# A change to a kernel

A Trainium2 kernel in raw Bass. Each change is traced through the code before it is run; then its result is given, and at the end why.

## The inputs

From the reference program:

~~~python
kernel_name = 'mk_macaron_d1_jaxref_r8_fdc081'
_drawn_inputs = setup_inputs
def setup_inputs(seed: int=0):
    np.random.seed(seed)
    _w = jnp.asarray
    def _L0_attn_setup():
        import jax, jax.numpy as jnp
        import numpy as np
        EMBED_DIM = 128
        NUM_HEADS = 16
        HEAD_DIM = EMBED_DIM // NUM_HEADS
        MASKED = True
        key = jax.random.key(seed)
        ks = jax.random.split(key, 9)
        B, S, E = (4, 256, EMBED_DIM)
        sc = 1.0 / np.sqrt(E)
        return {'x': jax.random.normal(ks[0], (B, S, E), jnp.float32), 'wq': jax.random.normal(ks[1], (E, E), jnp.float32) * sc, 'bq': jax.random.normal(ks[2], (E,), jnp.float32) * 0.02, 'wk': jax.random.normal(ks[3], (E, E), jnp.float32) * sc, 'bk': jax.random.normal(ks[4], (E,), jnp.float32) * 0.02, 'wv': jax.random.normal(ks[5], (E, E), jnp.float32) * sc, 'bv': jax.random.normal(ks[6], (E,), jnp.float32) * 0.02, 'wo': jax.random.normal(ks[7], (E, E), jnp.float32) * sc, 'bo': jax.random.normal(ks[8], (E,), jnp.float32) * 0.02}
    _L0_attn_in = _L0_attn_setup()
    def _L0_ffn_setup():
        import jax, jax.numpy as jnp
        import numpy as np
        N_EXP = 8
        TOP_K = 2
        CAPACITY_FACTOR = 1.25
        key = jax.random.key(seed)
        ks = jax.random.split(key, 5)
        B, T, D = (4, 128, 128)
        H = 4 * D
        E = N_EXP
        x = jax.random.normal(ks[0], (B, T, D), jnp.float32)
        gate_w = jax.random.normal(ks[1], (D, E), jnp.float32) * 0.02
        c_fc = jax.random.normal(ks[2], (E, D, H), jnp.float32) * 0.02
        fc_bias = jnp.zeros((E, 1, H), jnp.float32)
        c_proj = jax.random.normal(ks[3], (E, H, D), jnp.float32) * 0.02
        proj_bias = jnp.zeros((E, 1, D), jnp.float32)
        return dict(x=x, gate_w=gate_w, c_fc=c_fc, fc_bias=fc_bias, c_proj=c_proj, proj_bias=proj_bias)
    _L0_ffn_in = _L0_ffn_setup()
    _d = {'L0_attn_x': _L0_attn_in['x'], 'L0_attn_wq': _L0_attn_in['wq'], 'L0_attn_bq': _L0_attn_in['bq'], 'L0_attn_wk': _L0_attn_in['wk'], 'L0_attn_bk': _L0_attn_in['bk'], 'L0_attn_wv': _L0_attn_in['wv'], 'L0_attn_bv': _L0_attn_in['bv'], 'L0_attn_wo': _L0_attn_in['wo'], 'L0_attn_bo': _L0_attn_in['bo'], 'L0_ffn_gate_w': _L0_ffn_in['gate_w'], 'L0_ffn_c_fc': _L0_ffn_in['c_fc'], 'L0_ffn_fc_bias': _L0_ffn_in['fc_bias'], 'L0_ffn_c_proj': _L0_ffn_in['c_proj'], 'L0_ffn_proj_bias': _L0_ffn_in['proj_bias']}
    _x0 = _d['L0_attn_x']
    _d['L0_attn_x'] = jax.random.normal(jax.random.fold_in(jax.random.key(seed), 1), (4, 1024, 128), dtype=_x0.dtype)
    del _x0
    return _d
def setup_inputs(seed=0):
    import zlib
    import numpy as np
    out = dict(_drawn_inputs(seed))
    spreads = {'L0_ffn_fc_bias': (0.0, 0.452), 'L0_ffn_proj_bias': (0.0, 0.1)}
    factors = {'L0_attn_bq': 8.0, 'L0_attn_bk': 8.0, 'L0_attn_bo': 2.694}
    for name, (base, spread) in spreads.items():
        noise = np.random.default_rng([zlib.crc32(name.encode()), seed]).standard_normal(out[name].shape)
        drawn = base * np.exp(spread * noise) if base else spread * noise
        out[name] = jnp.asarray(drawn.astype(out[name].dtype))
    for name, factor in factors.items():
        out[name] = (out[name] * factor).astype(out[name].dtype)
    return out
~~~

## The kernel

This version passes the check below. Parts that the changes do not touch are left out, as marked.

~~~python
import concourse.bass as bass
from concourse import mybir
from contextlib import ExitStack
def macaron_block_kernel(nc, x, wq, bq, wk, bk, wv, bv, wo, bo, gate_w, c_fc, fc_bias, c_proj, proj_bias, out):
    f32, bf16, i32 = mybir.dt.float32, mybir.dt.bfloat16, mybir.dt.int32
    ALU, ACT, AX = mybir.AluOpType, mybir.ActivationFunctionType, mybir.AxisListType
    P = 128
    B, S, D = x.shape
    N = B * S
    E, _, F = c_fc.shape
    FB = F // P
    T = S // P
    NT = N // P
    NH, DH = 16, D // 16
    TOPK = 2
    CAP = int(1.25 * N * TOPK / E)
    CT = CAP // P
    EPS = 1e-5
    NEG = -3.0e38
    ROW = D + 4
    C_ID, C_P0, C_P1 = D, D + 1, D + 2
    SKIP = 1.0e6
    HS = 4
    NG = NH // HS
# ... lines 25 to 30 stand in the diff
    UNITS = [(1, k) for k in range(T)] + [(0, k) for k in range(T // 2)]
    NU = len(UNITS)
    UNITS_LAST = UNITS[T:] + UNITS[:T]
    def units_of(last):
        return UNITS_LAST if last else UNITS
    def second_from(last):
        return T // 2 if last else T
    def unit_queries(u, last=False):
        hf, kb = units_of(last)[u]
        q0 = max(hf * HALF, kb * P)
        return q0, (hf + 1) * HALF - q0
    MASKED = [u for u in range(NU) if UNITS[u][1] * P >= UNITS[u][0] * HALF]
    MASKED_LAST = [u for u in range(NU) if UNITS_LAST[u][1] * P >= UNITS_LAST[u][0] * HALF]
    def masked_of(last):
        return MASKED_LAST if last else MASKED
    HB = T // 2
    M_COLS = 10
    M_DIAG = 6
# ... lines 49 to 54 left out
        for _, segs, row, col in full:
            for pair in range(2):
                MUNITS.append((hf, pair, segs, row, col, False))
        for segs, row, col in ends:
# ... lines 59 to 77 left out
    SLOT = {use: i % 3 for i, use in enumerate(RING)}
# ... lines 79 to 113 left out
    PRO = ["x_t0", "q0", "k0", "v0", "x_t1", "q1", "k1", "v1", ("max1", 0)]
    FIRST_USES, MID_USES, LAST_USES = bank_uses(True, False), bank_uses(False, False), bank_uses(False, True)
# ... lines 116 to 123 left out
    q_stack = nc.dram_tensor("q_stack", [B * NH * KS, S], bf16, kind="Internal").ap()
    k_stack = nc.dram_tensor("k_stack", [B * NH * KS, S], bf16, kind="Internal").ap()
    max_rows = nc.dram_tensor("max_rows", [2 * 3 * HS, HALF], bf16, kind="Internal").ap()
    whole = ExitStack()
    with whole:
# ... lines 129 to 132 left out
        def sem(name):
            return whole.enter_context(nc.semaphore(name))
        sb = maker(whole)
        two_banks = [whole.enter_context(nc.psum_tensor(f"banks{i}", [P, 2, 512], f32)) for i in range(4)]
        bank = [two_banks[i // 2][:, i % 2, :] for i in range(8)]
        ident = sb("ident", [P, P])
        identb = sb("identb", [P, P], bf16)
        before = sb("before", [P, P], bf16)
# ... lines 141 to 146 left out
        tok_id = sb("tok_id", [P, T])
        slot_of = sb("slot_of", [P, CT])
        sign = sb("sign", [P, T, TOPK])
        slot0 = sb("slot0", [P, T, TOPK])
        taken = sb("taken", [P, TOPK, E])
        firsts = sb("firsts", [P, E])
        seconds = sb("seconds", [P, E])
        total = sb("total", [P, E])
        is_first = sb("is_first", [P, E, CT])
        is_used = sb("is_used", [P, E, CT])
        window = sb("window", [P, E], i32)
        y_row = sb("y_row", [P, NT + T, TOPK], i32)
        y_w = sb("y_w", [P, NT, TOPK])
        e_base = sb("e_base", [P, E])
        iota_i = sb("iota_i", [P, 64], i32)
        iota_w = sb("iota_w", [P, P + E * CT], i32)
        wqT, wkT, wvT, woT = (sb(n, [P, P]) for n in ("wqT", "wkT", "wvT", "woT"))
        bq_c, bk_c = sb("bq_c", [P, 1]), sb("bk_c", [P, 1])
# ... lines 165 to 170 stand in the diff
        stat = sb("stat", [P, T, 6])
        mv = sb("mv", [P, T, 2])
        var_e = sb("var_e", [P, T])
        rstd = sb("rstd", [P, T])
        neg_mean = sb("neg_mean", [P, T])
        shift = sb("shift", [P, T])
        xT = sb("xT", [P, S])
        lg = sb("lg", [P, T, E])
        lg2 = sb("lg2", [P, T, E])
        eq = sb("eq", [P, T, E])
        cand = sb("cand", [P, T, E])
        top = sb("top", [P, T, TOPK])
        chosen = sb("chosen", [P, T, TOPK])
        hot = sb("hot", [P, T, TOPK, E], bf16)
        gap = sb("gap", [P, T])
        eg = sb("eg", [P, T])
        es = sb("es", [P, T])
        ranks = sb("ranks", [P, T, TOPK, E])
# ... lines 189 to 192 left out
        scattered = [sem("scattered")]
        rows_free = sem("rows_free")
        r_stat, r_rstd, r_shift, r_rows, r_hot, r_exp, r_idx, r_chain = (
            sem(n) for n in ("r_stat", "r_rstd", "r_shift", "r_rows", "r_hot", "r_exp", "r_idx", "r_chain"))
        passed = sem("passed")
# ... lines 198 to 211 left out
        class Steps:
            def __init__(self, eng, s, base, total):
                self.eng, self.s, self.base, self.total, self.k = eng, s, base, total, 0
            def __call__(self, ins):
                ins.then_inc(self.s, 1)
                self.k += 1
                self.eng.wait_ge(self.s, self.base + self.k)
# ... lines 219 to 226 left out
        def router_moments(dve, base):
            wait_apart(dve, r_chain, base + 1)
# ... lines 229 to 231 left out
            dve.wait_ge(r_chain, base + 2)
# ... lines 233 to 260 left out
        def router_top2(dve, lb, base, evac, evac_n):
            step = Steps(dve, r_chain, base, ROUTER_STEPS - 2)
# ... lines 263 to 267 left out
            def one_hot(l, k):
                wide = top[:, :, k:k + 1].broadcast_to([P, T, E])
# ... lines 270 to 272 left out
                return nc.vector.tensor_tensor(hot[:, :, k, :], place[:], chosen[:, :, k:k + 1].broadcast_to([P, T, E]),
# ... lines 274 to 276 left out
        def router_second(step):
            def one_hot(l, k):
                wide = top[:, :, k:k + 1].broadcast_to([P, T, E])
# ... lines 280 to 282 left out
                return nc.vector.tensor_tensor(hot[:, :, k, :], place[:], chosen[:, :, k:k + 1].broadcast_to([P, T, E]),
                                               ALU.is_equal)
            step(nc.vector.scalar_tensor_tensor(lg2[:], hot[:, :, 0, :], NEG, lg[:], ALU.mult, ALU.add))
# ... lines 286 to 301 left out
        def router_rank(rb, evac, step):
            W = TOPK * E
            tk = taken[:].rearrange("p k e -> p (k e)")
            step(nc.vector.tensor_tensor(ranks[:].rearrange("p t k e -> p t (k e)"),
                                         rb[:, 0:T * W].rearrange("p (t w) -> p t w", w=W),
                                         tk[:, None, :].broadcast_to([P, T, W]), ALU.add))
# ... lines 308 to 313 left out
        def router_places(step):
            nc.vector.tensor_scalar(over[:], rank[:], float(CAP), SKIP, ALU.is_ge, ALU.mult)
# ... lines 316 to 333 left out
        def router_windows(dve, s, at):
# ... lines 335 to 339 left out
            nc.vector.tensor_tensor(is_first[:], slot_of[:, None, :].broadcast_to([P, E, CT]),
                                    firsts[:, :, None].broadcast_to([P, E, CT]), ALU.is_lt).then_inc(s, 1)
            dve.wait_ge(s, at + 2)
            nc.vector.tensor_tensor(is_used[:], slot_of[:, None, :].broadcast_to([P, E, CT]),
                                    total[:, :, None].broadcast_to([P, E, CT]), ALU.is_lt).then_inc(s, 1)
# ... lines 345 to 349 left out
        def experts(tag, dest):
            rows_ld = [sem(f"rows_ld{tag}{i}") for i in range(2)]
            w_ld = [sem(f"w_ld{tag}{i}") for i in range(2)]
            t_full, t_evac, h_full, h_done, y_full, y_done, y_ready, added, e_chain = (
                sem(f"{n}{tag}") for n in ("t_full", "t_evac", "h_full", "h_done", "y_full", "y_done", "y_ready",
                                           "added", "e_chain"))
            with ExitStack() as part:
# ... lines 357 to 372 left out
                def _(sp):
# ... lines 374 to 378 left out
                    def load_weights(e, q):
# ... lines 380 to 384 left out
                        sp.dma_start(bpj[q][:], proj_bias.rearrange("e o d -> (e o) d")[bass.ds(e, 1), :]
                                     .broadcast_to([P, D])).then_inc(w_ld[q], 16)
# ... lines 387 to 444 left out
                def _(act):
                    def gelus(h, q):
                        e = 2 * h + q
                        for cc, (t0, n) in enumerate(CHUNKS):
# ... lines 449 to 459 left out
                def _(dve):
# ... lines 461 to 484 left out
                    def weighted(e, q, cc):
# ... lines 486 to 490 left out
                        nc.vector.tensor_tensor(y, y_bank[par][:, 0:n * P].rearrange("p (t d) -> p t d", d=D),
                                                bpj[q][:, None, :].broadcast_to([P, n, D]), ALU.add).then_inc(y_done, 1)
                        dve.wait_ge(y_done, c + 1)
                        nc.vector.tensor_tensor(y, y, pw[:, t0:t0 + n, None].broadcast_to([P, n, D]),
# ... lines 495 to 514 left out
                def _(pool):
                    def send(h, q):
                        e = 2 * h + q
                        wait_apart(pool, added, e * CT * 16)
                        for cc, (t0, n) in enumerate(CHUNKS):
                            wait_apart(pool, y_ready, NC * e + cc + 1)
                            for t in range(t0, t0 + n):
                                nc.gpsimd.indirect_dma_start(
                                    dest, bass.IndirectOffsetOnAxis(ap=ids[q][:, t:t + 1], axis=0), ys[q][:, t, :],
                                    None, bounds_check=N - 1, oob_is_err=False, compute_op=ALU.add).then_inc(added, 16)
                    pairs(nc.gpsimd, E // 2, send)
                    wait_apart(pool, added, E * CT * 16)
        U = NT // 2
        SLOTS = E * CT
        W = TOPK * E
        s_w, s_gate, s_zero = (sem(n) for n in ("s_w", "s_gate", "s_zero"))
        s_iota, s_const, s_cdve, s_wt = (sem(n) for n in ("s_iota", "s_const", "s_cdve", "s_wt"))
        x_ld = [sem(f"x_ld{i}") for i in range(B)]
        (x_stat, x_mom, x_pow, x_rstd, xt_full, xt_evac, lg_full, lg_done, hot_ok, gap_ok, exp_ok, rk_full, place_ok,
         a_eq, a_num, b_hot, table_full, slot_ok, d_chain) = (
            sem(n) for n in ("x_stat", "x_mom", "x_pow", "x_rstd", "xt_full", "xt_evac", "lg_full", "lg_done", "hot_ok",
                             "gap_ok", "exp_ok", "rk_full", "place_ok", "a_eq", "a_num", "b_hot", "table_full", "slot_ok",
                             "d_chain"))
        got = [[sem(f"got{i}{g}") for g in range(NC)] for i in range(2)]
# ... lines 539 to 545 stand in the diff
            sb1 = maker(part)
            wraw = sb1("wraw", [P, 4, P])
            braw = sb1("braw", [E * FB, P])
            xin = [sb1(f"xin{i}", [P, T, D]) for i in range(B)]
            xrow = [sb1(f"xrow{i}", [P, T, D]) for i in range(B)]
            xT1 = [sb1(f"xT1{i}", [P, S]) for i in range(2)]
            st1 = sb1("st1", [P, NT, 6])
            mv1 = sb1("mv1", [P, NT, 2])
            var1, rs1, nm1, sh1 = (sb1(n, [P, NT]) for n in ("var1", "rs1", "nm1", "sh1"))
            place1 = sb1("place1", [P, U, E])
            lgs, lgs2, eqs, cands = (sb1(n, [P, U, E]) for n in ("lgs", "lgs2", "eqs", "cands"))
            top1, chosen1, rank1, pos1 = (sb1(n, [P, NT, TOPK]) for n in ("top1", "chosen1", "rank1", "pos1"))
            hot1 = sb1("hot1", [P, NT, TOPK, E], bf16)
            gap1, eg1, es1, pr1, p21, fsel = (sb1(n, [P, NT]) for n in ("gap1", "eg1", "es1", "pr1", "p21", "fsel"))
            rks = sb1("rks", [P, U, W])
            fs1 = sb1("fs1", [P, NT, E])
            taken1 = [sb1(f"taken1{i}", [P, W]) for i in range(3)]
            over1 = sb1("over1", [P, U, TOPK])
# ... lines 564 to 591 left out
            def _(sp):
# ... lines 593 to 595 left out
                def load_weights(e):
# ... lines 597 to 600 left out
                    sp.dma_start(b_dn[q][:], proj_bias[e].broadcast_to([P, D])).then_inc(w1_ld[q], 16)
# ... lines 602 to 608 left out
                for e in range(E):
# ... lines 610 to 613 left out
                    for cc, (t0, n) in enumerate(CHUNKS):
# ... lines 615 to 624 left out
            def _(pool):
                nc.gpsimd.iota(iota_i[:, 0:CT], pattern=[[P, CT]], base=0, channel_multiplier=1)
                nc.gpsimd.iota(iota_i[:, 32:32 + T], pattern=[[P, T]], base=0, channel_multiplier=1)
                nc.gpsimd.iota(iota_i[:, 48:48 + E], pattern=[[-1, E]], base=E, channel_multiplier=0)
                nc.gpsimd.iota(iota_w[:, 0:P], pattern=[[1, P]], base=0, channel_multiplier=0)
                nc.gpsimd.iota(iota_w[:, P:P + SLOTS], pattern=[[1, SLOTS]], base=-SLOTS, channel_multiplier=0
                               ).then_inc(s_iota, 1)
                wait_apart(pool, s_cdve, 1)
                for tile_ in (ident, identb):
                    nc.gpsimd.affine_select(out=tile_[:], in_=tile_[:], compare_op=ALU.not_equal, fill=1.0, base=0,
                                            pattern=[[-1, P]], channel_multiplier=1).then_inc(s_const, 1)
                nc.gpsimd.affine_select(out=before[:], in_=before[:], compare_op=ALU.is_gt, fill=0.0, base=0,
                                        pattern=[[1, P]], channel_multiplier=-1).then_inc(s_const, 1)
                for b in range(B):
                    ts = slice(b * T, b * T + T)
                    pool.wait_ge(x_mom, b + 1)
                    nc.gpsimd.tensor_tensor(rs1[:, ts], var1[:, ts], half_neg[:], ALU.pow).then_inc(x_pow, 1)
                    pool.wait_ge(x_pow, b + 1)
# ... lines 643 to 648 stand in the diff
                    q = e % 2
                    wait(pool, tr_full, NC * (e - 1))
                    if e > 0:
                        pool.wait_ge(up_full, FB * (NC * (e - 1) + (2 if e == 1 else 1)))
                    for g, (t0, n) in enumerate(CHUNKS):
                        for t in range(t0, t0 + n):
                            nc.gpsimd.indirect_dma_start(
                                xe[q][:, t, :], None, xn_rows[:, :],
                                bass.IndirectOffsetOnAxis(ap=slot_tok[:, e * CT + t:e * CT + t + 1], axis=0),
                                bounds_check=N - 1, oob_is_err=False).then_inc(got[q][g], 16)
                for q in range(2):
                    for g, (t0, n) in enumerate(CHUNKS):
                        pool.wait_ge(got[q][g], 16 * n * E // 2)
            @block.vector
            def _(dve):
# ... lines 664 to 669 stand in the diff
                nc.vector.memset(taken1[0][:], 0.0)
                nc.vector.memset(zero[:], 0.0).then_inc(s_zero, 1)
                dve.wait_ge(s_const, 1)
                nc.vector.tensor_scalar(centre[:], ident[:], -1.0 / D, None, ALU.add).then_inc(gate_ok, 1)
                def stats(b):
                    dve.wait_ge(x_ld[b], 16)
                    for t in range(T):
                        i = nc.vector.bn_stats(st1[:, b * T + t, :], xin[b][:, t, :])
                    i.then_inc(x_stat, 1)
                    dve.wait_ge(x_stat, 2 * b + 1)
                    for t in range(T):
                        i = nc.vector.bn_aggr(mv1[:, b * T + t, :], st1[:, b * T + t, :])
                    i.then_inc(x_stat, 1)
                    dve.wait_ge(x_stat, 2 * b + 2)
                    ts = slice(b * T, b * T + T)
                    nc.vector.tensor_scalar(nm1[:, ts], mv1[:, ts, 0], -1.0, None, ALU.mult)
                    nc.vector.tensor_scalar(var1[:, ts], mv1[:, ts, 1], EPS, None, ALU.add).then_inc(x_mom, 1)
                for b in range(2):
# ... lines 688 to 698 left out
                nc.vector.tensor_copy(place[:], iota_i[:, None, 48:48 + E].broadcast_to([P, T, E]))
                nc.vector.tensor_copy(place1[:], iota_i[:, None, 48:48 + E].broadcast_to([P, U, E]))
# ... lines 701 to 709 left out
                def choose(c):
                    ts = slice(c * U, c * U + U)
# ... lines 712 to 716 left out
                    def one_hot(l, k):
                        step(nc.vector.tensor_tensor(eqs[:], l[:], top1[:, ts, k:k + 1].broadcast_to([P, U, E]),
# ... lines 719 to 721 left out
                        return nc.vector.tensor_tensor(hot1[:, ts, k, :], place1[:], chosen1[:, ts, k:k + 1]
                                                       .broadcast_to([P, U, E]), ALU.is_equal)
                    step(one_hot(lgs, 0))
                    step(nc.vector.scalar_tensor_tensor(lgs2[:], hot1[:, ts, 0, :], NEG, lgs[:], ALU.mult, ALU.add))
# ... lines 726 to 728 left out
                def rank(c):
                    ts = slice(c * U, c * U + U)
                    dve.wait_ge(rk_full, c + 1)
                    nc.vector.tensor_tensor(taken1[c + 1][:], taken1[c][:], rk_bank[c][:, U * W:U * W + W], ALU.add)
                    step(nc.vector.tensor_tensor(rks[:], rk_bank[c][:, 0:U * W].rearrange("p (t w) -> p t w", w=W),
                                                 taken1[c][:, None, :].broadcast_to([P, U, W]), ALU.add))
# ... lines 735 to 737 left out
                    nc.vector.tensor_scalar(over1[:], rank1[:, ts, :], float(CAP), SKIP, ALU.is_ge, ALU.mult)
# ... lines 739 to 747 left out
                def one_hots(c):
                    nc.vector.tensor_tensor(a_one[c][:], iota_high[:, None, None, :].broadcast_to([P, U, TOPK, SLOTS]),
                                            high_b[:, :, :, None].broadcast_to([P, U, TOPK, SLOTS]),
# ... lines 751 to 769 left out
                for n, w in enumerate((wqT, wkT, wvT, woT)):
# ... lines 771 to 773 left out
                step(nc.vector.tensor_tensor(is_first[:], slot_of[:, None, :].broadcast_to([P, E, CT]),
                                             firsts[:, :, None].broadcast_to([P, E, CT]), ALU.is_lt))
                dve.wait_ge(table_full, 2)
                wide = is_first[:].rearrange("p e t -> p (e t)")[:, None, :].broadcast_to([P, 2, SLOTS])
# ... lines 778 to 784 left out
                step(nc.vector.tensor_tensor(fs1[:], hot1[:, :, 1, :], firsts[:, None, :].broadcast_to([P, NT, E]), ALU.mult))
                step(nc.vector.tensor_reduce(fsel[:], fs1[:], AX.X, ALU.add))
                step(nc.vector.tensor_tensor(fsel[:], pos1[:, :, 1], fsel[:], ALU.is_ge))
# ... lines 788 to 807 left out
                def biased(e, q, use, cc):
# ... lines 809 to 813 left out
                    nc.vector.tensor_tensor(ye[q][:, t0:t0 + n, :], y_bank[(cc + NC * q) % 2][:, 0:n * P]
                                            .rearrange("p (t d) -> p t d", d=D),
                                            b_dn[q][:, None, :].broadcast_to([P, n, D]), ALU.add).then_inc(dn_done, 1)
# ... lines 817 to 835 left out
            def _(act):
                act.dma_start(gate[:], gate_w).then_inc(s_gate, 16)
                for n, w in enumerate((wq, wk, wv, wo)):
# ... lines 839 to 842 left out
                act.dma_start(bv_r[:], bv.rearrange("(o n) -> o n", o=1).broadcast_to([P, D])).then_inc(s_w, 16)
                act.dma_start(bo_r[:], bo.rearrange("(o n) -> o n", o=1).broadcast_to([P, D])).then_inc(s_w, 16)
# ... lines 845 to 856 left out
                act.wait_ge(gate_mm, 1)
                nc.scalar.copy(gate_c[:], bank[6][:, 424:424 + E]).then_inc(gate_ok, 1)
# ... lines 859 to 874 left out
                def gelus(h, q):
                    e = 2 * h + q
                    for cc, (t0, n) in enumerate(CHUNKS):
# ... lines 878 to 888 left out
            def _(pe):
# ... lines 890 to 898 left out
                def logits1(b):
                    if b == 0:
                        pe.wait_ge(gate_ok, 2)
# ... lines 902 to 927 left out
                pe.wait_ge(gate_ok, 1)
                nc.tensor.matmul(bank[6][:, 424:424 + E], centre[:], gate[:], start=True, stop=True).then_inc(gate_mm, 1)
# ... lines 930 to 997 left out
        m_full, m_done, s_full, e_done, masked, pv_done, o_done, c_full, c_evac, parts_ok, v_copied = (
            sem(n) for n in ("m_full", "m_done", "s_full", "e_done", "masked", "pv_done", "o_done", "c_full", "c_evac",
                             "parts_ok", "v_copied"))
        qa_ld = [sem(f"qa_ld{i}") for i in range(2)]
        qb_ld = [sem(f"qb_ld{i}") for i in range(2)]
        kp_ld = [sem(f"kp_ld{i}") for i in range(NG)]
        max_ld = [[sem(f"max_ld{hf}{i}") for i in range(2)] for hf in range(2)]
        max_st, x1_ld, x2_ld, x2_st, x2_bias, stack_st = (
            sem(n) for n in ("max_st", "x1_ld", "x2_ld", "x2_st", "x2_bias", "stack_st"))
        n_stat, n_rstd, n_done, n_chain, part_one, rest_ok, split_ok, cleared, p_chain, v_ones, ctx_chain, win2 = (
            sem(n) for n in ("n_stat", "n_rstd", "n_done", "n_chain", "part_one", "rest_ok", "split_ok", "cleared",
                             "p_chain", "v_ones", "ctx_chain", "win2"))
        half_ok, r_num, n_pow = (sem(n) for n in ("half_ok", "r_num", "n_pow"))
        l_mom, l_var, l_rstd, l_rows, l_hot, l_exp, l_idx = (
            sem(n) for n in ("l_mom", "l_var", "l_rstd", "l_rows", "l_hot", "l_exp", "l_idx"))
        l_chain = [sem(f"l_chain{i}") for i in range(2)]
        f_chain, f_var, f_rstd, f_norm, stack0_st = (sem(n) for n in ("f_chain", "f_var", "f_rstd", "f_norm", "stack0_st"))
        y_got = [sem(f"y_got{i}") for i in range(2)]
        y_scaled, y_first, x1_ok, x1_st, y_ix = (sem(n) for n in ("y_scaled", "y_first", "x1_ok", "x1_st", "y_ix"))
        with ExitStack() as part:
            sba = maker(part)
            qa = [sba(f"qa{i}", [P, HS // 2, S], bf16) for i in range(2)]
            qb = [sba(f"qb{i}", [P, HS // 2, S], bf16) for i in range(2)]
            kp = [sba(f"kp{i}", [P, HS // 2, S], bf16) for i in range(NG)]
            pt = [sba(f"pt{i}", [P, HS, 512]) for i in range(PTS)]
            v_all = sba("v_all", [P, B * T, NH, DH + 1])
            vs = [sba(f"vs{i}", [P, T, HS, VW]) for i in range(2)]
# ... lines 1025 to 1041 left out
            m_blk = [sba(f"m_blk{i}", [P, HS, HB, M_COLS]) for i in range(2)]
            m_of = [sba(f"m_of{i}", [P, HS, T // 2]) for i in range(2)]
            m_neg = sba("m_neg", [P, HS, T // 2])
            m_parts = [sba(f"m_parts{i}", [P, 3, HS, T // 2], bf16) for i in range(2)]
            MR = 3 * HS * T // 2
            m_rows = [sba(f"m_rows{i}", [MR, P], bf16) for i in range(2)]
            recip = sba("recip", [P, T // 2, HS])
            block = part.enter_context(nc.Block())
            ring, o_bank, c_bank = two_banks[0:3], bank[6], bank[7]
            m_bank = c_bank.bitcast(bf16)
            PRO_BANK = {name: bank[i] for i, name in enumerate(PRO[:8])}
            class Batch:
                def __init__(self, b, kind):
# ... lines 1055 to 1057 left out
                    if self.first:
                        base = len(PRO)
                    else:
                        base = len(PRO) + len(FIRST_USES) + (b - 1) * len(MID_USES)
                    self.at = {name: base + i for i, name in enumerate(uses)}
            pro_at = {name: i for i, name in enumerate(PRO)}
            tail_at = {name: TAIL_AT + i for i, name in enumerate(TAIL)}
# ... lines 1065 to 1079 left out
            STORES = 2 * (KS // DH) * 16
            @block.sync
            def _(sp):
                def load_stack(dst, stack, b, g, done):
                    src = stack[bass.ds(b * NH * KS + g * HS * KS, HS * KS), :].rearrange("(i s r) n -> s r i n", s=2, r=KS)
                    for s in range(2):
                        sp.dma_start(dst(s), src[s]).then_inc(done, 16)
                def load_q(dst, b, g, done):
                    load_stack(lambda s: dst[64 * s:64 * s + KS], q_stack, b, g, done)
                def load_k(b, g):
                    load_stack(lambda s: kp[g][64 * s:64 * s + KS], k_stack, b, g, kp_ld[g])
                def step(bt, g):
# ... lines 1092 to 1104 left out
                    if more:
                        wait_apart(sp, s_full, NS * n)
                        nb, ng = (b, g + 1) if g < NG - 1 else (b + 1, 0)
                        load_q(qb[1 - p], nb, ng, qb_ld[1 - p])
# ... lines 1109 to 1115 left out
                    if not (bt.final and g >= 2):
# ... lines 1117 to 1119 left out
                        load_q(qa[p], nb, ng, qa_ld[p])
# ... lines 1121 to 1126 left out
                def move(use, hf, b, g, k):
# ... lines 1128 to 1133 left out
                    for s in range(2):
                        src = max_rows[hf * 3 * HS:(hf + 1) * 3 * HS, :].rearrange("(c i s) n -> s c i n", c=3, s=2)[s]
                        dst = qb[par][64 * s + KS:64 * s + KS + 3]
                        sp.dma_start(dst[:, :, hf * HALF:(hf + 1) * HALF], src).then_inc(max_ld[hf][par], 16)
                def store_stacks(b):
                    wait_apart(sp, split_ok, 4 * (b + 1))
                    for stack, tiles, order in ((q_stack, parts[0], Q_PART), (k_stack, parts[1], K_PART)):
                        for c, j in enumerate(order):
                            dst = stack[bass.ds(b * NH * KS, NH * KS), :].rearrange("(h c d) n -> c h d n", h=NH, d=DH)[c]
                            sp.dma_start(dst, tiles[j][:]).then_inc(stack_st, 16)
                def store_first_stacks(h0, h1, done):
                    for j in range(3):
                        for which, stack, order in ((0, q_stack, Q_PART), (1, k_stack, K_PART)):
                            sp.wait_ge((part_one, rest_ok, split_ok)[j], 3 + which)
                            for c in range(len(order)):
                                if order[c] == j:
                                    dst = stack[0:NH * KS, :].rearrange("(h c d) n -> c h d n", h=NH, d=DH)[c]
# ... lines 1151 to 1159 left out
                store_first_stacks(0, HS, stack0_st)
                sp.wait_ge(stack0_st, STORES)
                wait_apart(sp, cleared, 2)
                load_q(qa[0], 0, 0, qa_ld[0])
                load_k(0, 0)
                load_q(qb[0], 0, 0, qb_ld[0])
                store_first_stacks(HS, NH, stack_st)
                wait_apart(sp, stack_st, STORES)
                load_q(qa[1], 0, 1, qa_ld[1])
# ... lines 1169 to 1177 left out
            def _(pe):
# ... lines 1179 to 1184 left out
                    else:
                        wait(pe, m_done, NM * (n + 1 if same else n) + k + 1)
                def score(par, g, n, u, pair):
                    last = n == NG * B - 1
                    hf, kb = units_of(last)[u]
                    q0, w = unit_queries(u, last)
                    for s in range(2):
                        rows_s = slice(64 * s, 64 * s + 64)
                        i = nc.tensor.matmul(ring[SLOT["score", 2 * u + pair]][:, s, 0:w],
                                             kp[g][rows_s, pair, kb * P:(kb + 1) * P],
                                             qb[par][rows_s, pair, q0:q0 + w], start=True, stop=True)
                    i.then_inc(s_full, 1)
                def maxima(g, b, m, slot):
                    par = g % 2
                    hf, pair, segs, _, _, diag = munits_of(is_last(b, g))[m]
                    if m == 0:
                        pe.wait_ge(qa_ld[par], LOADS * uses_of(b, g))
                        pe.wait_ge(kp_ld[g], LOADS * (b + 1))
# ... lines 1203 to 1209 stand in the diff
                                                 start=not diag or j == 0, stop=not diag)
# ... lines 1211 to 1218 stand in the diff
                def values(par, n, u):
                    last = n == NG * B - 1
                    hf, kb = units_of(last)[u]
                    q0, w = unit_queries(u, last)
                    turn_at = second_from(last)
                    if u in (0, turn_at):
                        wait(pe, o_done, 2 * n + u // turn_at)
                        if u == 0:
                            pe.wait_ge(v_copied, n + 1)
                    if u in masked_of(last):
                        pe.wait_ge(masked, len(MASKED) * n + masked_of(last).index(u) + 1)
                    else:
                        pe.wait_ge(e_done, NS * n + 2 * u + 2)
                    q = q0 - hf * HALF
                    for h in range(HS):
                        i = nc.tensor.matmul(o_bank[VW * h:VW * h + VW, q:q + w],
                                             vs[par][:, kb, h, :], pt[u % PTS][:, h, 0:w],
                                             start=u in (0, turn_at), stop=u in (turn_at - 1, NU - 1))
# ... lines 1237 to 1239 left out
                def max_rows_of(use, n, turn_no):
# ... lines 1241 to 1243 left out
                    nc.tensor.transpose(m_bank[0:MR, 0:P], m_parts[hf][:].rearrange("p c h t -> p (c h t)"),
                                        identb[:]).then_inc(c_full, 1)
                def turn(use, src, half, to=c_bank):
                    if to is c_bank:
                        bank_free(use)
                    for t in range(4):
                        i = nc.tensor.transpose(to[:, t * P:(t + 1) * P], src(4 * half + t), ident[:])
# ... lines 1251 to 1254 left out
                def project(use, w, half, to, ready):
                    bank_free(ready)
                    nc.tensor.matmul(to, w[:], xnT[:, half * 512:half * 512 + 512], start=True,
                                     stop=True).then_inc(c_full, 1)
                def by_token(use, srcT, w, half, to, ready):
                    bank_free(ready)
                    for t in range(4):
                        c = (4 * half + t) * P
                        i = nc.tensor.matmul(to[:, t * P:(t + 1) * P], srcT[:, c:c + P], w[:], start=True, stop=True)
                    i.then_inc(c_full, 1)
                def norm_task(at, name, b):
                    to = bank_of(at, name)
                    if name == "x_t0" and to is not c_bank:
                        pe.wait_ge(f_norm, 1)
                    elif name == "x_t0" or (name == "x_t1" and to is not c_bank):
                        pe.wait_ge(n_done, b + 1)
                    ready = at[name] if to is c_bank else at["x_t" + name[-1]] + 1
                    if name in ("x_t0", "x_t1"):
                        turn(at[name], lambda t: xn[:, t, :], int(name[-1]), to)
                    elif name[0] in "qk":
                        project(at[name], wqT if name[0] == "q" else wkT, int(name[-1]), to, ready)
                    else:
                        by_token(at[name], xnT, wvT, int(name[-1]), to, ready)
                def out_task(at, name, call):
                    to = bank_of(at, name)
                    if name in ("o_t0", "o_t1"):
                        turn(at[name], lambda t: ctx[:, t, :], int(name[-1]), to)
                    elif name in ("o_p0", "o_p1"):
                        by_token(at[name], ctxT, woT, int(name[-1]), to, at[name])
                    elif name in ("r_t0", "r_t1"):
                        if to is c_bank or name == "r_t0":
                            bank_free(at[name])
                        router_transpose(pe, call, 0, int(name[-1]), to, c_full)
                    elif name == "r_lg":
                        bank_free(at[name])
                        router_logits(pe, to, c_full)
                    else:
                        bank_free(at[name])
                        router_ranks(pe, call, to, c_full)
# ... lines 1294 to 1384 left out
            def _(act):
# ... lines 1386 to 1410 left out
                def second_part(use, which, half, slot):
                    s = slice(half * 512, half * 512 + 512)
                    act.wait_ge(c_evac, use + 1)
                    nc.scalar.copy(parts[which][1][:, s], rest[:, slot, :]).then_inc(rest_ok, 1)
# ... lines 1415 to 1434 left out
                def step(bt, g):
# ... lines 1436 to 1438 left out
                    for u in range(NU):
                        q0, w = unit_queries(u, is_last(b, g))
                        for pair in range(2):
# ... lines 1442 to 1444 left out
                            nc.scalar.activation(pt[u % PTS][:, 2 * pair:2 * pair + 2, 0:w],
                                                 ring[SLOT["score", 2 * u + pair]][:, :, 0:w], ACT.Exp,
# ... lines 1447 to 1484 left out
                def late_exp(half):
                    hs = slice(half * HB, half * HB + HB)
# ... lines 1487 to 1495 left out
            def _(dve):
                def reduce(n, m, slot):
                    last = n == NG * B - 1
                    hf, pair, segs, row, col, diag = munits_of(last)[m]
                    blocks = sum(k for _, _, k in segs)
                    heads = m_blk[hf][:, 2 * pair:2 * pair + 2]
                    if diag:
# ... lines 1503 to 1506 left out
                    nc.vector.tensor_reduce(dst, ring[slot][:, :, 0:blocks * P].rearrange("p s (j k) -> p s j k", k=P),
# ... lines 1508 to 1512 left out
                def context(use, n, g, hf):
                    dve.wait_ge(c_full, use + 1)
                    v = c_bank.rearrange("p (t h w) -> p t h w", t=4, h=HS)
                    nc.vector.reciprocal(recip[:], v[:, :, :, DH]).then_inc(ctx_chain, 1)
                    dve.wait_ge(ctx_chain, 2 * n + (1 if hf != (n == NG * B - 1) else 2))
                    nc.vector.tensor_tensor(
                        ctx[:, 4 * hf:4 * hf + 4, g * HS * DH:(g + 1) * HS * DH].rearrange("p t (h d) -> p t h d", h=HS),
                        v[:, :, :, 0:DH], recip[:, :, :, None].broadcast_to([P, 4, HS, DH]), ALU.mult).then_inc(c_evac, 1)
# ... lines 1521 to 1549 left out
                def first_sums(half):
                    chain, var_ok = (f_chain, f_var) if half == 0 else (n_chain, n_stat)
                    ts = slice(half * HB, half * HB + HB)
# ... lines 1553 to 1571 left out
                def third_part(which, half):
                    s = slice(half * 512, half * 512 + 512)
# ... lines 1574 to 1576 left out
                def remainder(use, b, which, half, src):
                    turn, slot = (2 * half + which, which) if b == 0 else (2 * which + half, half)
# ... lines 1579 to 1581 left out
                    nc.vector.scalar_tensor_tensor(rest[:, slot, :], src, (bq_c, bk_c)[which][:],
                                                   parts[which][0][:, half * 512:half * 512 + 512],
                                                   ALU.add, ALU.subtract).then_inc(c_evac, 1)
                def norm_task(at, name, b):
# ... lines 1586 to 1588 left out
                    elif name[0] == "v":
                        dve.wait_ge(c_full, at[name] + 1)
                        nc.vector.tensor_tensor(
                            v_all[:, bass.ds(b * T + 4 * half, 4), :, 0:DH],
                            bank_of(at, name).rearrange("p (t h d) -> p t h d", t=4, d=DH),
                            bv_r[:].rearrange("p (h d) -> p h d", d=DH)[:, None, :, :].broadcast_to([P, 4, NH, DH]),
# ... lines 1595 to 1661 left out
                def late_moments(half, use):
                    ts = slice(half * HB, half * HB + HB)
# ... lines 1664 to 1675 left out
                def late_norm(half):
                    ts = slice(half * HB, half * HB + HB)
# ... lines 1678 to 1687 left out
                def late_top2(half, step):
                    hs = slice(half * HB, half * HB + HB)
# ... lines 1690 to 1694 left out
                    def one_hot(l, k):
                        step(nc.vector.tensor_tensor(eq[:, hs], l[:, hs], top[:, hs, k:k + 1].broadcast_to([P, HB, E]),
# ... lines 1697 to 1699 left out
                        return nc.vector.tensor_tensor(hot[:, hs, k, :], place[:, hs],
                                                       chosen[:, hs, k:k + 1].broadcast_to([P, HB, E]), ALU.is_equal)
                    step(one_hot(lg, 0))
                    step(nc.vector.scalar_tensor_tensor(lg2[:, hs], hot[:, hs, 0, :], NEG, lg[:, hs], ALU.mult, ALU.add))
# ... lines 1704 to 1706 left out
                def late_rank(half, step):
                    hs = slice(half * HB, half * HB + HB)
# ... lines 1709 to 1715 left out
                    step(nc.vector.tensor_tensor(ranks[:, hs].rearrange("p t k e -> p t (k e)"),
                                                 c_bank[:, 0:HB * W2].rearrange("p (t w) -> p t w", w=W2),
                                                 tk[:, None, :].broadcast_to([P, HB, W2]), ALU.add))
                    nc.vector.tensor_tensor(tk, tk, c_bank[:, HB * W2:HB * W2 + W2], ALU.add).then_inc(c_evac, 1)
                    step(nc.vector.tensor_tensor(ranks[:, hs], ranks[:, hs], hot[:, hs], ALU.mult))
                    step(nc.vector.tensor_reduce(rank[:, hs], ranks[:, hs], AX.X, ALU.add))
                    nc.vector.tensor_scalar(over[:, hs], rank[:, hs], float(CAP), SKIP, ALU.is_ge, ALU.mult)
                    step(nc.vector.tensor_tensor(place_in[:, hs], rank[:, hs], sign[:, hs], ALU.mult))
                    step(nc.vector.scalar_tensor_tensor(place_in[:, hs], chosen[:, hs], -4.0 * CAP, place_in[:, hs], ALU.mult,
                                                        ALU.add))
                    step(nc.vector.tensor_tensor(place_in[:, hs], place_in[:, hs], over[:, hs], ALU.add))
                    dve.wait_ge(l_exp, half + 1)
                    step(nc.vector.tensor_scalar(es[:, hs], eg[:, hs], 1.0, None, ALU.add))
                    step(nc.vector.reciprocal(gap[:, hs], es[:, hs]))
                    nc.vector.tensor_copy(dst[:, :, C_P0], gap[:, hs])
                    nc.vector.tensor_tensor(dst[:, :, C_P1], gap[:, hs], eg[:, hs], ALU.mult)
                    nc.vector.tensor_tensor(late_ix[half][:].rearrange("p k t -> p t k"), place_in[:, hs], slot0[:, hs],
# ... lines 1733 to 1745 stand in the diff
                nc.vector.memset(v_all[:, :, :, DH], 1.0).then_inc(v_ones, 1)
                first_x1(0)
                first_sums(0)
                first_norm(0)
                norm_task(pro_at, "q0", 0)
                norm_task(pro_at, "k0", 0)
                first_x1(1)
                first_sums(1)
                third_part(0, 0)
                third_part(1, 0)
                norm_task(pro_at, "v0", 0)
                first_norm(1)
                norm_task(pro_at, "q1", 0)
                norm_task(pro_at, "k1", 0)
                third_part(0, 1)
                third_part(1, 1)
                norm_task(pro_at, "v1", 0)
# ... lines 1763 to 1778 left out
            def _(pool):
                PART_STEPS = 4
                def split_max(n, turn_no, k, used):
# ... lines 1782 to 1785 left out
                    base, c = PART_STEPS * k, [0]
                    def step(i):
                        c[0] += 1
                        i.then_inc(p_chain, 1)
                        wait_apart(pool, p_chain, base + c[0])
# ... lines 1791 to 1796 left out
                def third_part(b, which, half):
                    k = 4 * b + 2 * which + half
                    s = slice(half * 512, half * 512 + 512)
# ... lines 1800 to 1802 left out
                def copy_v(b, g, n, ready):
# ... lines 1804 to 1806 left out
                    nc.gpsimd.tensor_copy(vs[g % 2][:, :, :, 0:DH + 1],
                                          v_all[:, bass.ds(b * T, T), g * HS:(g + 1) * HS, :]).then_inc(v_copied, 1)
                def mask(n, u):
                    wait_apart(pool, e_done, NS * n + 2 * u + 2)
                    v = pt[u % PTS][:, :, 0:P]
                    nc.gpsimd.affine_select(out=v, in_=v, compare_op=ALU.is_ge, fill=0.0, base=0,
                                            pattern=[[0, HS], [1, P]], channel_multiplier=-1).then_inc(masked, 1)
# ... lines 1814 to 1825 left out
                def scale(b, half):
                    wait_apart(pool, y_got[half], 16 * TOPK * HB * (b + 1))
                    v = gy[:, half * HB:half * HB + HB]
                    nc.gpsimd.tensor_tensor(v, v, y_w[:, bass.ds(b * T + half * HB, HB), :, None]
                                            .broadcast_to([P, HB, TOPK, D]), ALU.mult).then_inc(y_scaled, 1)
                def add_x1(b, half):
                    s = slice(half * HB, half * HB + HB)
# ... lines 1833 to 1838 left out
                def bias_x2(b):
                    wait_apart(pool, x2_ld, 16 * (b + 1))
                    nc.gpsimd.tensor_tensor(x2[:], x2[:], bo_r[:, None, :].broadcast_to([P, T, D]), ALU.add).then_inc(x2_bias, 1)
                def late_rstd(half):
                    hs = slice(half * HB, half * HB + HB)
# ... lines 1844 to 1900 left out
                def first_rstd(half):
                    ts = slice(half * HB, half * HB + HB)
# ... lines 1903 to 1926 left out
def kernel(**inputs):
# ... lines 1928 to 1937 left out
    for i, (shape, dtype) in enumerate(_OUTS):
# ... lines 1939 to 1944 left out
~~~

## The check

Each version is built for the chip and then run in the instruction-level simulator with its race detector on. The run must end, and the outputs must be finite and agree with the reference within bounds. A version can fail by a data race, a semaphore race, a deadlock, NaN or inf, wrong values, a read of memory that it has not written, or a refusal by the build. The simulator fills memory that was never written with NaN and refuses most reads of bytes that still belong to an earlier tile.

## Change 1, to the kernel above

~~~diff
--- before.py
+++ after.py
@@ -25,6 +25,7 @@
     Q_PART = [0, 0, 0, 1, 1, 2]
     K_PART = [0, 1, 2, 0, 1, 0]
     KS = len(Q_PART) * DH
+    EDGE, STEP = KS + 4, 32
     HALF = S // 2
     SCALE = float(DH) ** -0.5
     VW = 32
@@ -165,6 +166,7 @@
         bv_r, bo_r = sb("bv_r", [P, P]), sb("bo_r", [P, P])
         bias_up = sb("bias_up", [P, E * FB])
         causal = sb("causal", [P, HS, P], bf16)
+        q_edge, k_edge = (sb(n, [P, P], bf16) for n in ("q_edge", "k_edge"))
         rows = [sb("rows", [P, T, ROW])]
         rows_l = sb("rows_l", [P, HB, ROW])
         late_ix = [sb(f"late_ix{i}", [P, TOPK, HB], i32) for i in range(2)]
@@ -539,7 +541,7 @@
         w1_ld = [sem(f"w1_ld{i}") for i in range(2)]
         y_st = [sem(f"y_st{i}") for i in range(2)]
         bucket_zero, xn_st = sem("bucket_zero"), sem("xn_st")
-        gate_mm, gate_ok = sem("gate_mm"), sem("gate_ok")
+        gate_mm, gate_ok, s_edge = sem("gate_mm"), sem("gate_ok"), sem("s_edge")
         tr_full, tr_evac, up_full, up_done, dn_full, dn_done, bias_ok = (
             sem(n) for n in ("tr_full", "tr_evac", "up_full", "up_done", "dn_full", "dn_done", "bias_ok"))
         with ExitStack() as part:
@@ -643,6 +645,19 @@
                     nc.gpsimd.tensor_tensor(sh1[:, ts], nm1[:, ts], rs1[:, ts], ALU.mult).then_inc(x_rstd, 1)
                 nc.gpsimd.affine_select(out=causal[:], in_=causal[:], compare_op=ALU.is_ge, fill=NEG, base=0,
                                         pattern=[[0, HS], [-1, P]], channel_multiplier=1).then_inc(s_const, 1)
+                for k, s in enumerate((slice(0, 64), slice(64, 128))):
+                    nc.gpsimd.affine_select(out=q_edge[s], in_=q_edge[s], compare_op=ALU.is_ge, fill=NEG, base=STEP * EDGE,
+                                            pattern=[[1, P]], channel_multiplier=-STEP).then_inc(s_edge, 1)
+                    nc.gpsimd.affine_select(out=k_edge[s], in_=k_edge[s], compare_op=ALU.is_ge, fill=0.0, base=STEP * EDGE,
+                                            pattern=[[1, P]], channel_multiplier=-STEP).then_inc(s_edge, 1)
+                    pool.wait_ge(s_edge, 4 * k + 2)
+                    nc.gpsimd.affine_select(out=k_edge[s], in_=k_edge[s], compare_op=ALU.is_ge, fill=0.0,
+                                            base=STEP - 1 - STEP * EDGE, pattern=[[-1, P]],
+                                            channel_multiplier=STEP).then_inc(s_edge, 1)
+                    pool.wait_ge(s_edge, 4 * k + 3)
+                    nc.gpsimd.affine_select(out=k_edge[s], in_=k_edge[s], compare_op=ALU.is_ge, fill=1.0, base=-EDGE,
+                                            pattern=[[0, P]], channel_multiplier=1).then_inc(s_edge, 1)
+                    pool.wait_ge(s_edge, 4 * k + 4)
                 pool.wait_ge(slot_ok, 1)
                 pool.wait_ge(xn_st, 16 * B)
                 for e in range(E):
@@ -664,6 +679,8 @@
                 nc.vector.memset(ident[:], 0.0)
                 nc.vector.memset(identb[:], 0.0)
                 nc.vector.memset(before[:], 1.0)
+                nc.vector.memset(q_edge[:], 0.0)
+                nc.vector.memset(k_edge[:], 1.0)
                 nc.vector.memset(causal[:], 0.0).then_inc(s_cdve, 1)
                 nc.vector.memset(onesb[:], 1.0)
                 nc.vector.memset(half_neg[:], -0.5)
@@ -1203,7 +1220,7 @@
                     at = 0
                     for j, (qt, kb, blocks) in enumerate(segs):
                         for s in range(2):
-                            rows_s = slice(64 * s, 64 * s + 64)
+                            rows_s = slice(64 * s, 64 * s + (64 if diag else KS))
                             i = nc.tensor.matmul(ring[slot][:, s, at:at + blocks * P],
                                                  qa[par][rows_s, pair, qt * P:(qt + 1) * P],
                                                  kp[g][rows_s, pair, kb * P:(kb + blocks) * P],
@@ -1211,8 +1228,10 @@
                         at += blocks * P
                     if diag:
                         for s in range(2):
-                            i = nc.tensor.matmul(ring[slot][:, s, :], identb[:], causal[:].rearrange("p h k -> p (h k)"),
-                                                 start=False, stop=True)
+                            for j in range(0, P, STEP):
+                                to = ring[slot][j:j + STEP, s, :].rearrange("p (t k) -> p t k", k=P)[:, :, j:j + STEP]
+                                i = nc.tensor.matmul(to, identb[j:j + STEP, j:j + STEP], causal[j:j + STEP, :, j:j + STEP],
+                                                     start=False, stop=True)
                     i.then_inc(m_full, 1)
                 def uses_of(b, g):
                     return 2 * b + g // 2 + 1
@@ -1733,13 +1752,17 @@
                                             ALU.add).then_inc(l_idx, 1)
                 for t_ in m_blk:
                     nc.vector.memset(t_[:], NEG)
-                for t_ in qa + qb:
+                for t_ in qa:
+                    i = nc.vector.tensor_copy(t_[:].rearrange("p i (t q) -> p (i t) q", q=P),
+                                              q_edge[:, None, :].broadcast_to([P, HS // 2 * T, P]))
+                for t_ in qb:
                     i = nc.vector.memset(t_[:], 0.0)
                 i.then_inc(cleared, 1)
                 nc.vector.tensor_copy(tok_id[:], tok_id0[:])
                 nc.vector.memset(taken[:], 0.0)
                 for t_ in kp:
-                    i = nc.vector.memset(t_[:], 1.0)
+                    i = nc.vector.tensor_copy(t_[:].rearrange("p i (t k) -> p (i t) k", k=P),
+                                              k_edge[:, None, :].broadcast_to([P, HS // 2 * T, P]))
                 i.then_inc(cleared, 1)
                 for t_ in vs:
                     nc.vector.memset(t_[:], 0.0)
~~~

### Trace

1. The diff, hunk by hunk.
 - Constants: `EDGE = KS + 4`, `STEP = 32`. `Q_PART` has 6 entries and DH = 8, so KS = 48 and EDGE = 52.
 - New SBUF tiles `q_edge`, `k_edge`: [128, 128] bf16, 256 bytes per partition each.
 - New semaphore `s_edge`.
 - Pool, first block: eight `affine_select` instructions on 64-row halves of the new tiles, after the one for `causal`.
 - Vector, first block: memsets of `q_edge` to 0 and `k_edge` to 1, before the increment of `s_cdve`.
 - PE `maxima`: operand rows are 64 when `diag`, else 48.
 - PE diagonal: one 128-row causal matmul per bank becomes four 32×32 tiles.
 - Vector, attention block: `qa` and `kp` are filled from the edge tiles; `qb` is still zeroed.

2. Pool operands. Does Pool touch the tiles before the memsets end? The memsets stand ahead of `nc.vector.memset(causal[:], 0.0).then_inc(s_cdve, 1)` on the same queue, and Pool runs `wait_apart(pool, s_cdve, 1)` before any select. Per the Trainium skill's ScalarE/VectorE queue description, that queue is strict FIFO, so the marked memset is behind both new ones. All operands are SBUF, which GpSimd may use.

3. Pool chain counts. For k = 0: q select makes 1, first k select makes 2, wait 2; second k select makes 3, wait 3; third makes 4, wait 4. For k = 1: 5, 6, wait 6; 7, wait 7; 8, wait 8. Each read-modify-write of `k_edge[s]` has a wait on the earlier one, and the wait at 2 needs both outstanding increments. The halves touch disjoint partitions. No wait is met by the wrong increment. The later `slot_ok` wait gains only a delay, since nothing in the new chain depends on later Vector work.

4. Values, taking p as the row inside the half. `q_edge` keeps 0 where 32·52 + x − 32p ≥ 0. Row 48: 128 + x, kept. Row 52: x ≥ 0, all zero. Row 53: NEG for x < 32. Row 54: NEG for x < 64. Row 55: NEG for x < 96. Rows 56 to 63: NEG everywhere.
 `k_edge` after its first select has ones at row 53 for x ≥ 32, row 54 for x ≥ 64, row 55 for x ≥ 96, zeros from row 56. The second keeps 31 − 32·52 − x + 32p ≥ 0, so row 52 keeps x ≤ 31, row 53 x ≤ 63, row 55 x ≤ 127, and rows under 52 go to zero. The third puts 1.0 back where p − 52 < 0. Final: rows 0..51 are 1; row 52+b is 1 exactly on keys 32b..32b+31; rows 56..63 are 0.

5. Is p counted from the slice's start in the second half? The same bases serve `slice(64, 128)`, which needs channel 0 to be partition 64. The printed selects elsewhere span all 128 partitions, so they do not decide it. The Trainium skill does not say for this instruction. An absolute count would zero all of rows 64 to 127 in `k_edge`, since its first select would fail everywhere there, and would lose the max terms. The instruction takes a start address and a channel count, which favours the relative reading, but this remains an open risk.

6. Product in a diagonal block. For key x in strip b, only row 52+b of k is nonzero among rows 52..63, so query q gets NEG iff q < 32b, exactly once. At b = 0 row 52 of q is 0; at b = 3 queries under 96 get NEG. Rows 56..63 give NEG × 0 = ±0. Rows 48..51 give 0 × 1. The bf16 value near −3e38 is finite, and adding a score does not overflow fp32. So strictly-upper 32×32 squares are masked here, and only the four squares on the diagonal need `causal`.

7. Causal tiles. `to` is partitions j..j+31, columns (t, j..j+31) for t = 0..3: shape [32, 4, 32]. The moving operand `causal[j:j+32, :, j:j+32]` is [32, 4, 32] as HS = 4; the stationary is the 32×32 identity. Out[q, t, k] gains causal[j+q, t, j+k], which is NEG for k > q. Those squares received zero from step 6, so NEG is never doubled. At j = 96 the tile position is (96, 96), legal by the TensorE page.

8. Accumulation bits. With `diag`, `start` is true only for j = 0 of the segment loop, and the later segments write disjoint columns. Each score matmul writes all 128 partitions, so bits are set across every quadrant for its columns. The old causal matmul covered all 512 columns, in agreement with four diagonal blocks. The new tiles have `start=False` and add. Off-diagonal squares have no final `stop=True`; by the PSUM page that flag has no effect in hardware.

9. Bank conflict? Tiles j = 0 and j = 32 are different row tiles writing one 2 KiB bank. The PSUM page quotes a vendor rule against simultaneous access by different row tiles, while its measured collision was in one bank × quadrant. Here each j writes its own quadrant. The 64-row score for s = 1 precedes four tiles in the other bank, and PE writes land in issue order. A checker keyed on the bare bank could object; quadrant keying does not. This is the residual concern.

10. Completion. `i.then_inc(m_full, 1)` sits on s = 1, j = 96, the last issued. The same page states that matmuls start and complete in program order, so `reduce` sees all eight tiles.

11. Off-diagonal units read rows 64s..64s+47: 48 rows, start 0 or 64. Edge rows, whose NEG would corrupt them, are excluded, and the removed rows formerly contributed 0 × 1.

12. `score` still reads 64 rows of `kp` and `qb`. `qb` rows 48..50 carry the max rows and 51..63 are zero; `kp` rows 48..50 remain 1 by step 4. The exponent's shift is intact, and zeros in `kp` rows 56..63 meet zeros.

13. Fill copies. `qa` as [P, (2·8) = 16, 128] matches `broadcast_to([P, 16, P])`; `kp` likewise. The first `cleared` increment is on the last `qb` memset, behind both `qa` copies; the second is on the last `kp` copy. SP waits `cleared` 2 before `load_q(qa[0]...)`, and the loads write only 48 rows per half, leaving the edge rows alone.

14. Who orders Pool's selects before Vector's copies? No printed Vector wait names `s_edge`. Pool waits for 8 itself inside the first block, and the attention tiles reuse the memory of the first block's `ExitStack`, with a new `nc.Block()` afterwards. Lines after the first block are partly left out; the block boundary has to carry this order, and Pool reaches it only after its own wait.

15. Weighing. The arithmetic, counts and shapes all close. Riskiest new access: the 32×32 accumulating writes of different row tiles into one bank, closed by disjoint quadrants and in-order PE. Next comes the slice-relative channel index. Forecast: a pass, with a bank conflict or wrong values as the alternatives.

Verdict before the run: it passes the check (chance of passing: 75 in 100).

### Result

The version passed the check. It also gave the right result on a Trainium2 chip.

## Why change 1 passed

A near version failed with a data race:

~~~text
PsumBankConflict: PSUM bank conflict (core 0): PE WRITE(banks0) and the earlier PE WRITE(banks0) both use PSUM bank 0, partitions 0-31, and nothing orders them: the earlier instruction is PE instruction #751 and engine PE is only synchronized with PE instructions through #734. PSUM collision: two Tensor Engine matmuls from different row tiles (stationary operands at SBUF partitions 0 and 32, tiling mode 32x128) write the same PSUM bank quadrant (partitions 0-127 and 0-127) without ordering. The PE array runs different row tiles of one tiling mode concurrently; on trn2 this is NRT error 1004 (PSUM_COLLISION) at 4 or more fp32 columns per matmul and silently wrong sums at 1-2 columns.
[cut]
~~~

From that version to this one:

~~~diff
--- before.py
+++ after.py
@@ -1230,6 +1230,6 @@
                         for s in range(2):
                             for j in range(0, P, STEP):
-                                to = ring[slot][:, s, :].rearrange("p (t k) -> p t k", k=P)[:, :, j:j + STEP]
-                                i = nc.tensor.matmul(to, identb[j:j + STEP, :], causal[j:j + STEP, :, j:j + STEP],
+                                to = ring[slot][j:j + STEP, s, :].rearrange("p (t k) -> p t k", k=P)[:, :, j:j + STEP]
+                                i = nc.tensor.matmul(to, identb[j:j + STEP, j:j + STEP], causal[j:j + STEP, :, j:j + STEP],
                                                      start=False, stop=True)
                     i.then_inc(m_full, 1)
~~~

The easiest place to break is the causal add on the diagonal: one 128-row matmul per bank becomes four matmuls whose stationary operands start at partitions 0, 32, 64 and 96, so four row tiles write one PSUM bank.

The near version used `identb[j:j + STEP, :]`, a 32x128 tile, so each of the four wrote partitions 0-127. Its message names the rule: different row tiles of one tiling mode run concurrently and may not write one bank quadrant unordered. The pair it prints starts at partitions 0 and 32. The PSUM page states the same collision per bank × quadrant.

This version keeps them apart with `to = ring[slot][j:j + STEP, s, :]` and `identb[j:j + STEP, j:j + STEP]`: tile j writes only partitions j..j+31, one quadrant each.

Shrinking the output loses nothing: `identb[j:j + STEP, :]` is zero outside columns j..j+31, so the near version added only zeros on the other partitions. Each 32-key strip of `causal` only ever mattered in its own 32×32 square plus the squares above it in the same key strip. Those upper squares are now masked inside the 64-row product: row 52+b of `k_edge` is 1 only on keys 32b..32b+31, and the same row of `q_edge` is NEG for queries below 32b. Off-diagonal units stop at `KS` = 48 rows, so they never read the edge rows, and `load_q` and `load_k` write only those 48.

The trace in hindsight. The forecast was right. Step 9 decided it: "each j writes its own quadrant". Its added reason, "PE writes land in issue order", echoed in step 15 as "in-order PE", is false as protection here: the near version issued its four row tiles in the same order, and the message says nothing orders them. Only the disjoint quadrants close it. The PSUM page's issue-order sentence disagrees with the message on this point, though its collision section agrees.

The other counts recompute: EDGE 52, `s_edge` 4 and 8, rows 48..63. The pass does not by itself settle step 5: an absolute count would leave rows 64 to 127 of `k_edge` zero and drop the max shift there, but the context is divided by its own sum, so the values could come out right without that shift. Step 9's doubt about a bank-keyed checker is settled. Step 14 rested on left-out lines; no race was reported.

To carry over. When a matmul is split into row tiles that accumulate into one PSUM bank, check that each tile's output partitions fall in a quadrant of their own, or that a wait or an explicit drain orders the tiles; issue order on the Tensor Engine does not separate row tiles of one tiling mode.
